# A change to a kernel

A Trainium2 kernel in raw Bass. Each change is traced through the code before it is run; then its result is given, and at the end why.

## The inputs

From the reference program:

~~~python
kernel_name = 'mk_adj_resnorm_d4_adj_r2_6266d7'
~~~

The reference program's inputs, by name, type and shape:

~~~text
x: float32 [64, 128, 256]
adj: float32 [128, 128]
L0_gnn_w3_w: float32 [256, 512]
L0_gnn_w3_b: float32 [256]
L0_gnn_u3_w: float32 [256, 256]
L0_gnn_u3_b: float32 [256]
L0_gnn_w4_w: float32 [256, 512]
L0_gnn_w4_b: float32 [256]
L0_gnn_w5_w: float32 [256, 512]
L0_gnn_w5_b: float32 [256]
L0_gnn_u5_w: float32 [256, 256]
L0_gnn_u5_b: float32 [256]
L1_gnn_Wq: float32 [256, 256]
L1_gnn_Wk: float32 [256, 256]
L1_gnn_Wv: float32 [256, 256]
L2_gnn_w_qkv: float32 [256, 768]
L2_gnn_w_proj: float32 [256, 256]
L2_gnn_b_proj: float32 [256]
L2_gnn_ln_gamma: float32 [256]
L2_gnn_ln_beta: float32 [256]
L3_gnn_W: float32 [256, 256]
L3_gnn_a: float32 [512, 1]
L3_gnn_beta: float32 [1]
~~~

## The kernel

This version passes the check below. Parts that the changes do not touch are left out, as marked.

~~~python
import concourse.bass as bass
from concourse import mybir
from contextlib import ExitStack
F32 = mybir.dt.float32
F16 = mybir.dt.float16
ALU = mybir.AluOpType
ACT = mybir.ActivationFunctionType
AX = mybir.AxisListType
B, N, D, H = 64, 128, 256, 8
P = 128
GB = 4
NG = B // GB
T = GB * N
KC = D // P
HD = D // H
HC = P // HD
ITERS = 3
EPS = 1e-5
# ... lines 19 to 23 left out
def gru_steps(more):
    out = []
    for it in range(ITERS):
        for s in GRU_STEPS:
# ... lines 28 to 37 stand in the diff
    t += [("score", 0), ("score", 1), ("score", 2), ("score", 3)]
    for b in range(GB):
# ... lines 40 to 63 stand in the diff
        self.per_group, self.step = per_group, step
        self.base = base
    def setup(self, eng):
        eng.sem_inc(self.sem, self.base)
    def at(self, g, k):
        return (g * self.per_group + k) * self.step + self.base
def build(nc, x, adj, w3_w, w3_b, u3_w, u3_b, w4_w, w4_b, w5_w, w5_b, u5_w, u5_b, Wq, Wk, Wv,
          w_qkv, w_proj, b_proj, ln_gamma, ln_beta, W3l, a3l, beta3l, out):
    ctx = ExitStack()
    with ctx:
        def sb(name, shape, dt=F32):
            return ctx.enter_context(nc.sbuf_tensor(name, shape, dt))
        def hilo(name, shape):
            return sb(name + "_hi", shape, F16), sb(name + "_lo", shape, F16)
        def sig(name, per_group, step=1, base=0):
            return Signal(ctx, nc, name, per_group, step, base)
# ... lines 80 to 82 left out
        half = sb("half", [P, 6 * GB])
        gru_bias = sb("gru_bias", [P, 3, KC])
# ... lines 85 to 89 left out
        WR, WZR, WH = hilo("WR", [P, KC, D]), hilo("WZR", [P, KC, D]), hilo("WH", [P, KC, D])
        UG, UH = hilo("UG", [P, KC, D]), hilo("UH", [P, KC, D])
# ... lines 92 to 96 left out
        hT = sb("hT", [P, KC, T])
        xT = sb("xT", [P, KC, T])
        hTs, hNs = hilo("hTs", [P, KC, T]), hilo("hNs", [P, GB, D])
# ... lines 100 to 110 stand in the diff
        u1 = sb("u1", [P, GB, D])
        junk = sb("junk", [P, N])
        norm2 = sb("norm2", [P, GB])
        q2s, k2s = hilo("q2s", [P, KC, T]), hilo("k2s", [P, KC, T])
        v2s = hilo("v2s", [P, GB, D])
        qst, kst = sb("qst", [3 * HD, H, T], F16), sb("kst", [3 * HD, H, T], F16)
        sm = sb("sm", [P, 2, HC * N])
        nmax = sb("nmax", [P, 2 * GB, HC])
        rsum = sb("rsum", [P, 2 * GB, HC])
        rinv = sb("rinv", [P, 2 * GB, HC])
# ... lines 121 to 139 stand in the diff
        def bank(name):
# ... lines 141 to 148 stand in the diff
        x_kept = sig("x_kept", 1)
        xT_ps, hT0 = sig("xT_ps", KC), sig("hT0", KC)
        hT_hi, hT_lo = sig("hT_hi", KC * ITERS), sig("hT_lo", KC * ITERS)
        hN_hi, hN_lo = sig("hN_hi", 2 * ITERS), sig("hN_lo", 2 * ITERS)
        a_ps, a_hi, a_lo = sig("a_ps", 6), sig("a_hi", 6), sig("a_lo", 6)
        r_ps, r_t, rh_f, rh_hi, rh_lo = (sig(n, 6) for n in ("r_ps", "r_t", "rh_f", "rh_hi", "rh_lo"))
# ... lines 155 to 164 stand in the diff
        q2_hi, q2_lo, k2_hi, k2_lo, v2_hi, v2_lo = (sig(n, 2) for n in
                                                    ("q2_hi", "q2_lo", "k2_hi", "k2_lo", "v2_hi", "v2_lo"))
        stacked = sig("stacked", 6 * HC, 16)
        sm_f, nmax_f, ex_f = sig("sm_f", 8), sig("nmax_f", 8), sig("ex_f", 8)
        pT_hi, pT_lo = sig("pT_hi", 8), sig("pT_lo", 8)
        rinv_f, o_f = sig("rinv_f", GB), sig("o_f", GB)
        oT_hi, oT_lo, proj_f = sig("oT_hi", 2), sig("oT_lo", 2), sig("proj_f", 2)
        base_f, baseo_f, y2_f = sig("base_f", 1), sig("baseo_f", 1), sig("y2_f", 1)
        h3_f, h3_hi, h3_lo, bh_f = sig("h3_f", GB), sig("h3_hi", 1), sig("h3_lo", 1), sig("bh_f", 1)
        presum_f, edge_f, enmax_f, eex_f, erinv_f = (sig("presum_f", 1), sig("edge_f", 2), sig("enmax_f", 1),
                                                    sig("eex_f", 1), sig("erinv_f", 1))
        a3_hi, a3_lo, g3_f, m3_f, e3_f, p3_f, y3_f = (sig("a3_hi", 1), sig("a3_lo", 1), sig("g3_f", GB, base=GB),
# ... lines 177 to 186 stand in the diff
        for b in range(GB):
            FREED["out1", b], FREED["head_out", b], FREED["h3", b] = (n2_f, b + 1), (o_f, b + 1), (h3_f, b + 1)
        for s in range(2 * GB):
# ... lines 190 to 200 stand in the diff
            eng.sem_inc(passed.sem, 1)
        stage = {}
        def staged(name, home, cols):
            stage[name] = home.rearrange("p a b -> p (a b)")[:, 0:KC * cols].rearrange("p (k d) -> p k d", k=KC)
# ... lines 205 to 212 stand in the diff
        wr_f, wzr_f, wh_f = o_n[:, 0:2, :], proj_o[:, 0:2, :], base2[:, 0:2, :]
        wa_f = sb("wa_f", [P, KC, 2])
        wa_t = ln_g[:, :, :]
# ... lines 216 to 220 left out
        WN = [(WQ2, qkv_home[:, :, 0:D], W_SCALE * HD ** -0.5), (WK2, qkv_home[:, :, D:2 * D], W_SCALE),
              (WV2, qkv_home[:, :, 2 * D:3 * D], W_SCALE), (WP2, stage["wp"], W_SCALE),
              ((WG[0][:, :, 0:D], WG[1][:, :, 0:D]), stage["wg"], W_SCALE),
              ((WG[0][:, :, D:D + 2], WG[1][:, :, D:D + 2]), wa_f, W_SCALE)]
        block = ctx.enter_context(nc.Block())
# ... lines 226 to 245 stand in the diff
            nc_dma += [(dst, src.rearrange("(k p) d -> p k d", p=P)) for dst, src in LOADS]
            nc_dma += [(qkv_home, w_qkv.rearrange("(k p) d -> p k d", p=P))]
# ... lines 248 to 253 left out
            with nc.allow_non_contiguous_dma("biases, one element per partition"):
# ... lines 255 to 257 left out
                for dst, src in nc_dma:
                    sp.dma_start(dst, src).then_inc(w_in.sem, 16)
            def load_x(g, first=False):
                if not first:
                    wait(sp, x_kept, g - 1, 1)
                    wait(sp, xT_ps, g - 1, KC)
                    wait(sp, hN_lo, g - 1, 2)
                sp.dma_start(x_in[:, :, :], x_of(g, x)).then_inc(x_loaded.sem, 16)
            def stack(g):
                for j in range(HC):
                    for dst, src, parts, lo_done in ((qst, q2s, (0, 0, 1), q2_lo), (kst, k2s, (0, 1, 0), k2_lo)):
                        if j == 0:
                            wait(sp, lo_done, g, 2)
                        for r, part in enumerate(parts):
# ... lines 272 to 289 stand in the diff
            pool.memset(ident[:, :], 0.0).then_inc(consts.sem, 1)
            pool.memset(half[:, :], -0.5).then_inc(consts.sem, 1)
            pool.wait_ge(consts.sem, 2)
            pool.affine_select(out=ident[:, :], in_=ident[:, :], compare_op=ALU.not_equal, fill=1.0, base=0,
                               pattern=[[-1, P]], channel_multiplier=1).then_inc(consts.sem, 1)
            pool.wait_ge(consts.sem, 3)
            def gru(step, it, g):
                k0 = KC * it
                h = xT if it == 0 else hT
                if step == "next_x":
                    for p in range(2):
                        ps = slice(2 * p, 2 * p + 2)
                        wait(pool, hN_hi, g + 1, p + 1)
                        pool.tensor_tensor(hNs[1][:, ps, :], x_in[:, ps, :], hNs[0][:, ps, :], ALU.subtract)\
                            .then_inc(hN_lo.sem, 1)
                    for c in range(KC):
                        wait(pool, hT_hi, g + 1, c + 1)
                        wait(pool, hT0, g + 1, c + 1)
                        pool.tensor_tensor(hTs[1][:, c, :], xT[:, c, :], hTs[0][:, c, :], ALU.subtract)\
                            .then_inc(hT_lo.sem, 1)
                if step == "gated":
                    for c in range(KC):
                        wait(pool, rh_hi, g, k0 + c + 1)
                        pool.tensor_tensor(rhs_[1][:, c, :], rh2[:, c, :], rhs_[0][:, c, :], ALU.subtract)\
                            .then_inc(rh_lo.sem, 1)
                if step == "candidate":
                    for c in range(KC):
                        wait(pool, c_t, g, k0 + c + 1)
                        pool.tensor_tensor(diff[:, c, :], cand[:, c, :], h[:, c, :], ALU.subtract)\
                            .then_inc(d_f.sem, 1)
                if step == "state" and it + 1 < ITERS:
                    for c in range(KC):
                        wait(pool, hT_hi, g, k0 + KC + c + 1)
                        pool.tensor_tensor(hTs[1][:, c, :], hT[:, c, :], hTs[0][:, c, :], ALU.subtract)\
# ... lines 324 to 335 stand in the diff
                                       vr[0][:, :, D:D + N], ALU.subtract).then_inc(rm_lo.sem, 1)
# ... lines 337 to 348 stand in the diff
                    wait(pool, h3_hi, g, 1)
                    pool.tensor_tensor(h3s[1][:, :, :], h3f[:, :, 0:D], h3s[0][:, :, :], ALU.subtract)\
                        .then_inc(h3_lo.sem, 1)
                    pool.tensor_scalar(bh[:, :, :], h3f[:, :, 0:D], beta_b[:, 0:1], 0.0, ALU.mult, ALU.add)\
                        .then_inc(bh_f.sem, 1)
                if step == "elu":
                    wait(pool, relu_f, g, 1)
                    pool.tensor_tensor(bh[:, :, :], bh[:, :, :], xs[2][:, :, :], ALU.add).then_inc(p3_f.sem, 1)
# ... lines 357 to 360 left out
        def _(pe):
            def mm3(dst, lhsT, rhs, first, last, again=False):
                pe.matmul(dst, lhsT[0], rhs[0], start=first, stop=False, skip_group_check=again)
                pe.matmul(dst, lhsT[0], rhs[1], start=False, stop=False, skip_group_check=again)
                return pe.matmul(dst, lhsT[1], rhs[0], start=False, stop=last, skip_group_check=again)
            def pair(t, *idx):
                return t[0][idx], t[1][idx]
            def project(dst, w, c, act, first, last, again=False):
                for k in range(KC):
                    r = mm3(dst, pair(w, slice(None), k, slice(c * P, (c + 1) * P)), pair(act, slice(None), k),
                            first and k == 0, last and k == KC - 1, again)
                return r
# ... lines 373 to 399 left out
            def gru(step, it, g):
                k0 = KC * it
# ... lines 402 to 408 stand in the diff
                        r.then_inc(xT_ps.sem, 1)
                if step == "spread":
                    if it == 0 and not (isinstance(g, int) and g == 0):
                        wait(pe, y0, g - 1, 2)
                    wait(pe, hN_lo, g, k0 + 2)
# ... lines 414 to 420 left out
                if step == "keep":
                    wait(pe, hT_lo, g, k0 + 2)
                    for c in range(KC):
                        project(SG[c][:, :], UG, c, hTs, True, False)
                if step == "reset":
                    wait(pe, a_lo, g, k0 + 2)
                    for c in range(KC):
# ... lines 428 to 434 stand in the diff
                        project(SG[c][:, :], WZR, c, aTs, False, True, again=True).then_inc(z_ps.sem, 1)
# ... lines 436 to 445 stand in the diff
                            r = pe.transpose(SA[b // 2][:, (b % 2) * D + c * P:(b % 2) * D + (c + 1) * P],
                                             hT[:, c, b * N:(b + 1) * N], ident[:, :])
# ... lines 448 to 459 stand in the diff
                free_bank(step, k, g)
# ... lines 461 to 467 stand in the diff
                    wait(pe, x_lo, g, 2 if step == "q1T" else 4)
                    r = project(t[:, :], dict(q1T=WQK, q2T=WQ2, k2T=WK2)[step], k, xTs, True, True)
# ... lines 470 to 508 left out
                elif step == "proj":
                    wait(pe, oT_lo, g, 2)
                    for b in range(2):
                        bb = 2 * k + b
                        for kk in range(KC):
# ... lines 514 to 522 stand in the diff
                    for b in range(GB):
                        r = pe.transpose(t[:, b * N:(b + 1) * N],
                                         h3f[:, b, D + 1:D + 2].broadcast_to([P, P]), ident[:, :])
                elif step == "attT":
                    wait(pe, eex_f, g, 1)
                    for b in range(GB):
                        r = pe.transpose(t[:, b * N:(b + 1) * N], eex[:, b * N:(b + 1) * N], ident[:, :])
                elif step == "out3":
                    wait(pe, a3_lo, g, 1)
                    wait(pe, h3_lo, g, 1)
# ... lines 533 to 539 stand in the diff
            def scaled(dst, src_, scale, done):
                act.activation(dst, src_, ACT.Copy, scale=scale).then_inc(done.sem, 1)
            for i, (dst, _, scale, cols) in enumerate(WT):
# ... lines 543 to 552 left out
            def gru(step, it, g):
                k0 = KC * it
                if step == "next_x":
                    if not (isinstance(g, int) and g == -1):
                        wait(act, a_ps, g, KC * ITERS)
# ... lines 558 to 561 left out
                    for c in range(KC):
                        wait(act, xT_ps, g + 1, c + 1)
                        act.activation(hTs[0][:, c, :], SA[c][:, :], ACT.Copy).then_inc(hT_hi.sem, 1)
                    for c in range(KC):
                        act.activation(xT[:, c, :], SA[c][:, :], ACT.Copy).then_inc(hT0.sem, 1)
# ... lines 567 to 570 left out
                if step == "spread":
                    for c in range(KC):
                        wait(act, a_ps, g, k0 + c + 1)
                        scaled(aTs[0][:, c, :], SA[c][:, :], 1 / ADJ_SCALE, a_hi)
                if step == "reset":
                    for c in range(KC):
                        wait(act, r_ps, g, k0 + c + 1)
                        act.activation(t_reset[:, c, :], SG[c][:, :], ACT.Tanh, bias=gru_bias[:, 0, c:c + 1],
                                       scale=0.5 / W_SCALE).then_inc(r_t.sem, 1)
                if step == "update":
                    for c in range(KC):
                        wait(act, z_ps, g, k0 + c + 1)
                        act.activation(t_update[:, c, :], SG[c][:, :], ACT.Tanh, bias=gru_bias[:, 1, c:c + 1],
                                       scale=0.5 / W_SCALE).then_inc(z_t.sem, 1)
# ... lines 585 to 591 stand in the diff
                        wait(act, h_new, g, k0 + c + 1)
                        act.activation(hTs[0][:, c, :], hT[:, c, :], ACT.Copy).then_inc(hT_hi.sem, 1)
                if step == "nodes" and it + 1 < ITERS:
                    for p in range(2):
                        wait(act, hN_ps, g, k0 + p + 1)
                        act.activation(hNs[0][:, 2 * p:2 * p + 2, :], SA[p][:, :].rearrange("p (b d) -> p b d", b=2),
                                       ACT.Copy).then_inc(hN_hi.sem, 1)
            def tail(step, k, g):
                if step in ("head_out", "proj", "out3"):
                    return
                if (step, k) in TILE:
                    t = tile(step, k)
# ... lines 604 to 611 stand in the diff
                    scaled(vr[0][:, pairs, 0:D], t[:, :].rearrange("p (b d) -> p b d", b=2), 1 / W_SCALE, v1_hi)
                elif step == "rel":
                    wait(act, rm_f, g, 1)
                    scaled(vr[0][:, :, D:D + N], rm[:, :].rearrange("p (b n) -> p b n", b=GB), 1.0, rm_hi)
                elif step == "out1":
                    act.activation(u1[:, k, :], t[:, 0:D], ACT.Copy).then_inc(u1_f.sem, 1)
# ... lines 618 to 623 left out
                elif step == "score":
                    wait(act, nmax_f, g, k + 1)
                    for j in range(HC):
                        r = act.activation(ex[:, k % 4, j * N:(j + 1) * N], sm[:, k % 2, j * N:(j + 1) * N], ACT.Exp,
                                           bias=nmax[:, k, j:j + 1], accum_out=rsum[:, k, j:j + 1])
# ... lines 629 to 637 left out
                elif step == "edge":
                    wait(act, h3_f, g, GB)
                    for b in range(GB):
                        r = act.activation(presum[:, b * N:(b + 1) * N], t[:, b * N:(b + 1) * N], ACT.Identity,
                                           bias=h3f[:, b, D:D + 1])
                    r.then_inc(presum_f.sem, 1)
                elif step == "edge_soft":
                    wait(act, enmax_f, g, 1)
                    for b in range(GB):
                        r = act.activation(eex[:, b * N:(b + 1) * N], edge[:, b * N:(b + 1) * N], ACT.Exp,
                                           bias=enmax[:, b:b + 1], accum_out=ersum[:, b:b + 1])
# ... lines 649 to 651 left out
                elif step == "elu":
                    wait(act, g3_f, g, GB)
                    act.activation(bh[:, :, :], g3[:, :, :], ACT.Relu).then_inc(relu_f.sem, 1)
                    wait(act, m3_f, g, 1)
                    act.activation(e3[:, :, :], m3[:, :, :], ACT.Exp).then_inc(e3_f.sem, 1)
            run_all(act, "act", gru, tail)
        @block.vector
        def _(dve):
            def low(dst, src_, scale, hi, done):
                dve.scalar_tensor_tensor(out=dst, in0=src_, scalar=scale, in1=hi, op0=ALU.mult, op1=ALU.subtract)\
                    .then_inc(done.sem, 1)
            g3_f.setup(dve)
            dve.wait_ge(w_in.sem, 16 * N_LOADS)
            count = 0
            def prepared(ins):
                nonlocal count
                count += 1
# ... lines 669 to 683 left out
                prepared(dve.tensor_tensor(wa_t[:, 2 * i:2 * i + 2, :], stage["wg"],
                                           a_bc[:, i:i + 1, :].broadcast_to([P, KC, D]), ALU.mult))
# ... lines 686 to 699 left out
            def gru(step, it, g):
                k0 = KC * it
                h = xT if it == 0 else hT
                if step == "spread":
                    for c in range(KC):
# ... lines 705 to 710 stand in the diff
                                                 op0=ALU.add, op1=ALU.mult).then_inc(rh_f.sem, 1)
                        wait(dve, rh_f, g, k0 + c + 1)
                        dve.tensor_copy(rhs_[0][:, c, :], rh2[:, c, :]).then_inc(rh_hi.sem, 1)
                if step == "blend":
# ... lines 715 to 724 stand in the diff
                        ps = slice(2 * p, 2 * p + 2)
                        t = SA[p][:, :].rearrange("p (b d) -> p b d", b=2)
                        if it + 1 < ITERS:
                            wait(dve, hN_hi, g, k0 + 2 + p + 1)
                            dve.tensor_tensor(hNs[1][:, ps, :], t, hNs[0][:, ps, :], ALU.subtract)\
                                .then_inc(hN_lo.sem, 1)
                        else:
# ... lines 732 to 760 stand in the diff
                    wait(dve, q1_hi, g, k + 1)
                    low(q1s[1][:, k, :], t[:, :], 1 / W_SCALE, q1s[0][:, k, :], q1_lo)
# ... lines 763 to 779 left out
                elif step == "mix1":
                    wait(dve, rn_f, g, 1)
                    for b in range(GB):
                        dve.scalar_tensor_tensor(out=y[:, b, :], in0=u1[:, b, :], scalar=rstd[:, 5, b:b + 1],
                                                 in1=xs[0][:, b, :], op0=ALU.mult, op1=ALU.add).then_inc(y1_f.sem, 1)
# ... lines 785 to 811 left out
                elif step == "head_out":
# ... lines 813 to 817 left out
                    dve.tensor_tensor(o_n[:, k, :].rearrange("p (h d) -> p h d", h=H),
                                      t[:, 0:D].rearrange("p (h d) -> p h d", h=H), ri, ALU.mult).then_inc(o_f.sem, 1)
                elif step == "oT":
# ... lines 821 to 835 stand in the diff
                elif step == "edge_soft":
                    wait(dve, presum_f, g, 1)
                    ev = edge[:, :].rearrange("p (b m) -> p b m", b=GB)
                    ab = adj_n[:, :].rearrange("p (a n) -> p a n", a=1).broadcast_to([P, GB, N])
                    dve.scalar_tensor_tensor(out=edge[:, :], in0=presum[:, :], scalar=SLOPE, in1=presum[:, :],
                                             op0=ALU.mult, op1=ALU.max).then_inc(edge_f.sem, 1)
                    wait(dve, edge_f, g, 1)
                    dve.tensor_tensor(ev, ev, ab, ALU.mult).then_inc(edge_f.sem, 1)
# ... lines 844 to 846 left out
                elif step == "attT":
                    wait(dve, eex_f, g, 1)
                    dve.reciprocal(erinv[:, :], ersum[:, :]).then_inc(erinv_f.sem, 1)
                    wait(dve, a3_hi, g, 1)
                    low(aT3[1][:, :, :], t[:, :].rearrange("p (b n) -> p b n", b=GB), 1.0, aT3[0][:, :, :], a3_lo)
                elif step == "out3":
# ... lines 853 to 855 left out
                    for b in range(2):
                        bb = 2 * k + b
                        dve.scalar_tensor_tensor(out=g3[:, bb, :], in0=t[:, b * D:(b + 1) * D],
                                                 scalar=erinv[:, bb:bb + 1], in1=bh[:, bb, :],
                                                 op0=ALU.mult, op1=ALU.add).then_inc(g3_f.sem, 1)
                elif step == "elu":
                    wait(dve, g3_f, g, GB)
# ... lines 863 to 869 stand in the diff
        'L0_gnn_w5_w', 'L0_gnn_w5_b', 'L0_gnn_u5_w', 'L0_gnn_u5_b', 'L1_gnn_Wq', 'L1_gnn_Wk', 'L1_gnn_Wv',
        'L2_gnn_w_qkv', 'L2_gnn_w_proj', 'L2_gnn_b_proj', 'L2_gnn_ln_gamma', 'L2_gnn_ln_beta',
        'L3_gnn_W', 'L3_gnn_a', 'L3_gnn_beta']
def kernel(**inputs):
# ... lines 874 to 879 left out
    for name in _INS:
        a = _np.ascontiguousarray(inputs[name])
        arrays[f"in_{name}"] = a
        args.append(nc.dram_tensor(f"in_{name}", a.shape, _mybir.dt.from_np(a.dtype), kind="ExternalInput").ap())
    args.append(nc.dram_tensor("out_x", (B, N, D), F32, kind="ExternalOutput").ap())
# ... lines 885 to 887 left out
~~~

## The check

Each version is built for the chip and then run in the instruction-level simulator with its race detector on. The run must end, and the outputs must be finite and agree with the reference within bounds. A version can fail by a data race, a semaphore race, a deadlock, NaN or inf, wrong values, a read of memory that it has not written, or a refusal by the build. The simulator fills memory that was never written with NaN and refuses most reads of bytes that still belong to an earlier tile.

## Change 1, to the kernel above

~~~diff
--- before.py
+++ after.py
@@ -28,10 +28,10 @@
             out.append(("gru", s, it))
             if s == "fresh" and it == 0:
                 out.append(("gru", "x_keep", it))
-            if s == "gated" and it == ITERS - 1 and more:
+            if s == "candidate" and it == ITERS - 1 and more:
                 out.append(("gru", "next_x", it))
     return out
-def tail_steps():
+def att_steps():
     t = [("ln", 0), ("ln_out", 0), ("x1T", 0), ("x1T", 1), ("q1T", 0), ("q1T", 1), ("v1", 0), ("v1", 1), ("rel", 0)]
     t += [("out1", b) for b in range(GB)] + [("mix1", 0), ("ln", 1), ("ln_out", 1)]
     t += [("x2T", 0), ("x2T", 1), ("q2T", 0), ("q2T", 1), ("k2T", 0), ("k2T", 1), ("v2", 0), ("v2", 1)]
@@ -40,24 +40,25 @@
         t += [("probT", 2 * b), ("probT", 2 * b + 1), ("head_out", b)]
         if b + 2 < GB:
             t += [("score", 2 * b + 4), ("score", 2 * b + 5)]
-    t += [("oT", 0), ("oT", 1), ("proj", 0), ("proj", 1), ("ln", 2), ("ln_out", 2), ("mix2", 0), ("ln", 3), ("ln_out", 3)]
-    t += [("x3T", 0), ("x3T", 1)] + [("h3", b) for b in range(GB)]
+    t += [("oT", 0), ("oT", 1), ("proj", 0), ("proj", 1)]
+    return [("att",) + s for s in t]
+def end_steps():
+    t = [("ln", 2), ("ln_out", 2), ("mix2", 0), ("ln", 3), ("ln_out", 3), ("x3T", 0), ("x3T", 1)]
+    t += [("h3", b) for b in range(GB)]
     t += [("edge", 0), ("edge_soft", 0), ("attT", 0), ("out3", 0), ("out3", 1), ("elu", 0), ("ln", 4), ("ln_out", 4)]
-    return [("tail",) + s for s in t]
+    return [("end",) + s for s in t]
 NO_TILE = ("ln", "ln_out", "mix1", "mix2", "edge_soft", "elu")
-PE_TILES = [s[1:] for s in tail_steps() if s[1] not in NO_TILE]
-GRU_N = len(gru_steps(True))
-MERGE = {e: [round(len(tail_steps()) * (i + 1) / GRU_N) for i in range(GRU_N)]
-         for e in ("pe", "act", "dve", "pool")}
-def body_order(engine, more=True):
-    tail, out, taken = tail_steps(), [], 0
-    full = gru_steps(True)
-    for s, n in zip(full, MERGE[engine]):
-        if more or s[1] != "next_x":
-            out.append(s)
-        out += tail[taken:n]
-        taken = max(taken, n)
-    return out + tail[taken:]
+ATT_TILES = [s[1:] for s in att_steps() if s[1] not in NO_TILE]
+END_TILES = [s[1:] for s in end_steps() if s[1] not in NO_TILE]
+def _default():
+    n = dict(g=len(gru_steps(True)), a=len(att_steps()), e=len(end_steps()))
+    return "".join(c for _, c in sorted([((i + 0.5) / n[c], c) for c in "age" for i in range(n[c])]))
+MERGE = {e: _default() for e in ("pe", "act", "dve", "pool")}
+def body_order(engine, streams):
+    steps = {"g": gru_steps(True), "a": att_steps(), "e": end_steps()}
+    out = [steps[c].pop(0) for c in MERGE[engine]]
+    assert not any(steps.values())
+    return [s for s in out if s[0] in streams]
 class Signal:
     def __init__(self, ctx, nc, name, per_group, step=1, base=0):
         self.sem = ctx.enter_context(nc.semaphore(name))
@@ -100,11 +101,12 @@
         aTs, rhs_ = hilo("aTs", [P, KC, T]), hilo("rhTs", [P, KC, T])
         t_reset, t_update = sb("t_reset", [P, KC, T]), sb("t_update", [P, KC, T])
         cand, rh2 = sb("cand", [P, KC, T]), sb("rh2", [P, KC, T])
-        diff, step_ = sb("diff", [P, KC, T]), sb("step", [P, KC, T])
+        diff = sb("diff", [P, KC, T])
         gru_out = rh2[:, :, :].rearrange("p c t -> p (c t)").rearrange("p (b d) -> p b d", b=GB)
         y = sb("y", [P, GB, D])
-        xs = [sb("x1", [P, GB, D]), sb("x2", [P, GB, D]), sb("x3", [P, GB, D]), sb("x4", [P, GB, D])]
-        xTs = hilo("xTs", [P, KC, T])
+        y_end = sb("y_end", [P, GB, D])
+        xs = [sb("x1", [P, GB, D]), sb("x2", [P, GB, D]), sb("x3", [P, GB, D]), y_end]
+        xTs, x3Ts = hilo("xTs", [P, KC, T]), hilo("x3Ts", [P, KC, T])
         q1s = hilo("q1s", [P, KC, T])
         vr = hilo("vr", [P, GB, D + N])
         rm = sb("rm", [P, T])
@@ -121,19 +123,20 @@
         ex = sb("ex", [P, 4, HC * N])
         pTs = hilo("pTs", [P, 2, H, N])
         o_n = sb("o_n", [P, GB, D])
-        oTs = hilo("oTs", [P, KC, T])
+        oTs = q1s
         proj_o = sb("proj_o", [P, GB, D])
         base2 = sb("base2", [P, GB, D])
-        ln_o = u1
+        ln_o = sb("ln_o", [P, GB, D])
         ln_g = sb("ln_g", [P, GB, D])
         h3f = sb("h3f", [P, GB, D + 2])
         h3s = hilo("h3s", [P, GB, D])
-        presum, edge = sm[:, 0, :], sm[:, 1, :]
+        flat_o = ln_o[:, :, :].rearrange("p b d -> p (b d)")
+        presum, edge = flat_o[:, 0:T], flat_o[:, T:2 * T]
         enmax, ersum, erinv = sb("enmax", [P, GB]), sb("ersum", [P, GB]), sb("erinv", [P, GB])
-        eex = ex[:, 0, :]
+        eex = ln_g[:, :, :].rearrange("p b d -> p (b d)")[:, 0:T]
         aT3 = hilo("aT3", [P, GB, N])
-        bh = o_n
-        g3, m3, e3 = proj_o, ln_g, u1
+        bh = base2
+        g3, m3, e3 = y_end, ln_g, ln_o
         stats = sb("stats", [P, 5, GB, 6])
         meanvar = sb("meanvar", [P, 5, GB, 2])
         vareps, rstd = sb("vareps", [P, 6, GB]), sb("rstd", [P, 6, GB])
@@ -141,8 +144,8 @@
             return ctx.enter_context(nc.psum_tensor(name, [P, 512], F32))
         SA = [bank(f"SA{i}") for i in range(2)]
         SG = [bank(f"SG{i}") for i in range(2)]
-        SC = [bank(f"SC{i}") for i in range(2)]
         ST = [bank(f"ST{i}") for i in range(2)]
+        SE = [bank(f"SE{i}") for i in range(2)]
         w_in, consts = sig("w_in", 0, 16), sig("consts", 0)
         prep, wps, whi, wlo = sig("prep", 0), sig("wps", 0), sig("whi", 0), sig("wlo", 0)
         x_loaded = sig("x_loaded", 1, 16)
@@ -155,10 +158,15 @@
         z_ps, z_t, c_ps, c_t = (sig(n, 6) for n in ("z_ps", "z_t", "c_ps", "c_t"))
         d_f, u_f, h_new, hN_ps = (sig(n, 6) for n in ("d_f", "u_f", "h_new", "hN_ps"))
         y0 = sig("y0", 2)
-        tile_ps = sig("tile_ps", len(PE_TILES))
-        ln_stats, ln_aggr, ln_ve, ln_rstd, ln_out = (sig("ln_stats", 20), sig("ln_aggr", 20), sig("ln_ve", 5),
-                                                     sig("ln_rstd", 5), sig("ln_out", 20))
-        x_hi, x_lo = sig("x_hi", 3 * KC), sig("x_lo", 3 * KC)
+        tile_ps, etile_ps = sig("tile_ps", len(ATT_TILES)), sig("etile_ps", len(END_TILES))
+        LN_NAMES = (("ln_stats", GB), ("ln_aggr", GB), ("ln_ve", 1), ("ln_rstd", 1), ("ln_out", GB))
+        ln_att = {n: sig("att_" + n, 2 * c) for n, c in LN_NAMES}
+        ln_end = {n: sig("end_" + n, 3 * c) for n, c in LN_NAMES}
+        def ln_sig(name, k):
+            s = (ln_att if k < 2 else ln_end)[name]
+            return s, (k if k < 2 else k - 2) * s.per_group // (2 if k < 2 else 3)
+        x_hi, x_lo = sig("x_hi", 2 * KC), sig("x_lo", 2 * KC)
+        x3_hi, x3_lo = sig("x3_hi", KC), sig("x3_lo", KC)
         q1_hi, q1_lo, v1_hi, v1_lo = (sig(n, 2) for n in ("q1_hi", "q1_lo", "v1_hi", "v1_lo"))
         rm_f, rm_hi, rm_lo = (sig(n, 1) for n in ("rm_f", "rm_hi", "rm_lo"))
         u1_f, n2_f, rn_f, y1_f = sig("u1_f", GB), sig("n2_f", GB), sig("rn_f", 1), sig("y1_f", GB)
@@ -177,10 +185,10 @@
                                                       sig("m3_f", 1), sig("e3_f", 1), sig("p3_f", 1), sig("y3_f", 1))
         relu_f, lng_f = sig("relu_f", 1), sig("lng_f", 1)
         stored = sig("stored", 1, 16, base=16)
-        TILE = {name: i for i, name in enumerate(PE_TILES)}
+        TILE = {name: i for tiles in (ATT_TILES, END_TILES) for i, name in enumerate(tiles)}
         FREED = {}
         for c in range(2):
-            FREED["x1T", c], FREED["x2T", c], FREED["x3T", c] = (x_lo, c + 1), (x_lo, c + 3), (x_lo, c + 5)
+            FREED["x1T", c], FREED["x2T", c], FREED["x3T", c] = (x_lo, c + 1), (x_lo, c + 3), (x3_lo, c + 1)
             FREED["q1T", c], FREED["v1", c] = (q1_lo, c + 1), (v1_lo, c + 1)
             FREED["q2T", c], FREED["k2T", c], FREED["v2", c] = (q2_lo, c + 1), (k2_lo, c + 1), (v2_lo, c + 1)
             FREED["oT", c], FREED["proj", c], FREED["out3", c] = (oT_lo, c + 1), (proj_f, c + 1), (g3_f, 2 * c + 2)
@@ -190,11 +198,14 @@
             FREED["score", s], FREED["probT", s] = (sm_f, s + 1), (pT_lo, s + 1)
         FREED["rel", 0], FREED["edge", 0], FREED["attT", 0] = (rm_f, 1), (presum_f, 1), (a3_lo, 1)
         def tile(name, k):
-            return ST[TILE[name, k] % 2]
+            return (ST if (name, k) in ATT_TILES else SE)[TILE[name, k] % 2]
         def tile_full(eng, g, name, k):
-            eng.wait_ge(tile_ps.sem, tile_ps.at(g, TILE[name, k] + 1))
+            s = tile_ps if (name, k) in ATT_TILES else etile_ps
+            eng.wait_ge(s.sem, s.at(g, TILE[name, k] + 1))
         def wait(eng, s, g, k):
             eng.wait_ge(s.sem, s.at(g, k))
+        def first(g):
+            return isinstance(g, int) and g == 0
         passed = sig("passed", 0)
         def gate(eng, s, g, k):
             wait(eng, s, g, k)
@@ -205,8 +216,8 @@
             return stage[name]
         LOADS = [(staged("w3", t_reset, 2 * D), w3_w), (staged("w4", t_update, 2 * D), w4_w),
                  (staged("w5", cand, 2 * D), w5_w), (staged("u3", rh2, D), u3_w), (staged("u5", diff, D), u5_w),
-                 (staged("Wq", step_, D), Wq), (staged("Wk", xs[0], D), Wk), (staged("Wv", xs[1], D), Wv),
-                 (staged("wp", xs[3], D), w_proj), (staged("wg", y, D), W3l)]
+                 (staged("Wq", y_end, D), Wq), (staged("Wk", xs[0], D), Wk), (staged("Wv", xs[1], D), Wv),
+                 (staged("wp", h3f, D), w_proj), (staged("wg", y, D), W3l)]
         qkv_home = ex[:, :, :].rearrange("p a b -> p (a b)")[:, 0:KC * 3 * D].rearrange("p (k d) -> p k d", k=KC)
         a_bc = u1[:, 0:2, :]
         bias_in = sb("bias_in", [P, 5, KC])
@@ -226,20 +237,22 @@
         def x_of(g, src):
             return src[bass.ds(g * GB, GB)].rearrange("b n d -> n b d")
         def run_all(eng, name, gru, tail):
-            def body(g, more):
-                for kind, step, k in body_order(name, more):
-                    if kind == "gru":
-                        gru(step, k, g + 1)
-                    else:
+            def body(g, streams, more=True):
+                for kind, step, k in body_order(name, streams):
+                    if kind == "gru" and (more or step != "next_x"):
+                        gru(step, k, g + 2)
+                    if kind == "att":
+                        tail(step, k, g + 1)
+                    if kind == "end":
                         tail(step, k, g)
             gru("next_x", 0, -1)
-            for _, step, it in gru_steps(True):
-                gru(step, it, 0)
-            with eng.Fori(0, NG - 2) as g:
-                body(g, True)
-            body(NG - 2, False)
-            for _, step, k in tail_steps():
-                tail(step, k, NG - 1)
+            body(-2, ("gru",))
+            body(-1, ("gru", "att"))
+            with eng.Fori(0, NG - 3) as g:
+                body(g, ("gru", "att", "end"))
+            body(NG - 3, ("gru", "att", "end"), more=False)
+            body(NG - 2, ("att", "end"))
+            body(NG - 1, ("end",))
         @block.sync
         def _(sp):
             nc_dma = [(adj_n[:, :], adj)]
@@ -272,18 +285,21 @@
                             d = dst[HD * r:HD * (r + 1), :, :].rearrange("p (c j) t -> p c j t", j=HC)[:, :, j, :]
                             sp.dma_start(d, src[part][HD * j:HD * (j + 1), :, :]).then_inc(stacked.sem, 16)
             def store(g):
-                wait(sp, ln_out, g, 20)
+                wait(sp, ln_end["ln_out"], g, 3 * GB)
                 sp.dma_start(x_of(g, out), xs[3][:, :, :]).then_inc(stored.sem, 16)
             stored.setup(sp)
             load_x(0, first=True)
             load_x(1)
-            with sp.Fori(0, NG - 2) as g:
-                load_x(g + 2)
-                stack(g)
+            load_x(2)
+            stack(0)
+            with sp.Fori(0, NG - 3) as g:
+                load_x(g + 3)
+                stack(g + 1)
                 store(g)
-            for g in (NG - 2, NG - 1):
-                stack(g)
+            for g in (NG - 3, NG - 2):
+                stack(g + 1)
                 store(g)
+            store(NG - 1)
             wait(sp, stored, NG - 1, 1)
         @block.gpsimd
         def _(pool):
@@ -324,12 +340,16 @@
                             .then_inc(hT_lo.sem, 1)
             def tail(step, k, g):
                 if step == "ln":
-                    wait(pool, ln_ve, g, k + 1)
-                    pool.tensor_tensor(rstd[:, k, :], vareps[:, k, :], half[:, 0:GB], ALU.pow).then_inc(ln_rstd.sem, 1)
-                if step == "q2T" and k == 0:
-                    wait(pool, ln_out, g, 8)
+                    s, n = ln_sig("ln_ve", k)
+                    wait(pool, s, g, n + 1)
+                    pool.tensor_tensor(rstd[:, k, :], vareps[:, k, :], half[:, 0:GB], ALU.pow)\
+                        .then_inc(ln_sig("ln_rstd", k)[0].sem, 1)
+                if step == "ln" and k == 2:
                     lb = lnbeta_b[:, :].rearrange("p (a d) -> p a d", a=1).broadcast_to([P, GB, D])
                     pool.tensor_tensor(base2[:, :, :], xs[1][:, :, :], lb, ALU.add).then_inc(base_f.sem, 1)
+                    wait(pool, proj_f, g, 2)
+                    wait(pool, base_f, g, 1)
+                    pool.tensor_tensor(base2[:, :, :], base2[:, :, :], proj_o[:, :, :], ALU.add).then_inc(baseo_f.sem, 1)
                 if step == "rel":
                     wait(pool, rm_hi, g, 1)
                     pool.tensor_tensor(vr[1][:, :, D:D + N], rm[:, :].rearrange("p (b n) -> p b n", b=GB),
@@ -337,12 +357,8 @@
                 if step == "mix1":
                     wait(pool, n2_f, g, GB)
                     pool.tensor_tensor(rstd[:, 5, :], norm2[:, :], half[:, 0:GB], ALU.pow).then_inc(rn_f.sem, 1)
-                if step == "ln" and k == 2:
-                    wait(pool, proj_f, g, 2)
-                    wait(pool, base_f, g, 1)
-                    pool.tensor_tensor(base2[:, :, :], base2[:, :, :], proj_o[:, :, :], ALU.add).then_inc(baseo_f.sem, 1)
                 if step == "ln_out" and k == 2:
-                    wait(pool, ln_out, g, 12)
+                    wait(pool, ln_end["ln_out"], g, GB)
                     gb = gamma_b[:, :].rearrange("p (a d) -> p a d", a=1).broadcast_to([P, GB, D])
                     pool.tensor_tensor(ln_g[:, :, :], ln_o[:, :, :], gb, ALU.mult).then_inc(lng_f.sem, 1)
                 if step == "edge":
@@ -402,7 +418,7 @@
                 if step == "next_x":
                     wait(pe, x_loaded, g + 1, 1)
                     if not (isinstance(g, int) and g == -1):
-                        wait(pe, a_lo, g, KC * ITERS)
+                        wait(pe, c_t, g, KC * ITERS)
                     for c in range(KC):
                         for b in range(GB):
                             r = pe.transpose(SA[c][:, b * N:(b + 1) * N], x_in[:, b, c * P:(c + 1) * P], ident[:, :])
@@ -428,7 +444,7 @@
                         project(SG[c][:, :], WR, c, aTs, False, True).then_inc(r_ps.sem, 1)
                 if step == "fresh":
                     for c in range(KC):
-                        project(SC[c][:, :], WH, c, aTs, True, False)
+                        project(SA[c][:, :], WH, c, aTs, True, False)
                 if step == "update":
                     for c in range(KC):
                         wait(pe, r_t, g, k0 + c + 1)
@@ -436,10 +452,11 @@
                 if step == "candidate":
                     wait(pe, rh_lo, g, k0 + 2)
                     for c in range(KC):
-                        project(SC[c][:, :], UH, c, rhs_, False, True).then_inc(c_ps.sem, 1)
+                        project(SA[c][:, :], UH, c, rhs_, False, True).then_inc(c_ps.sem, 1)
                 if step == "nodes":
                     if it + 1 == ITERS and not (isinstance(g, int) and g == NG - 1):
                         wait(pe, hT0, g + 1, KC)
+                    wait(pe, c_t, g, k0 + KC)
                     for c in range(KC):
                         wait(pe, h_new, g, k0 + c + 1)
                         for b in range(GB):
@@ -448,12 +465,13 @@
                             if c == KC - 1 and b % 2:
                                 r.then_inc(hN_ps.sem, 1)
             def free_bank(name, k, g):
-                i = TILE[name, k]
+                tiles, i = ATT_TILES if (name, k) in ATT_TILES else END_TILES, TILE[name, k]
                 if i >= 2:
-                    s, n = FREED[PE_TILES[i - 2]]
+                    s, n = FREED[tiles[i - 2]]
                     wait(pe, s, g, n)
-                else:
-                    wait(pe, g3_f, g - 1, GB)
+                elif tiles is END_TILES or not first(g):
+                    s, n = FREED[tiles[max(j for j in range(len(tiles)) if j % 2 == i)]]
+                    wait(pe, s, g - 1, n)
             def tail(step, k, g):
                 if (step, k) not in TILE:
                     return
@@ -461,7 +479,8 @@
                 t = tile(step, k)
                 if step in ("x1T", "x2T", "x3T"):
                     layer = int(step[1]) - 1
-                    wait(pe, ln_out, g, GB * (1, 2, 4)[layer])
+                    s, n = ln_sig("ln_out", (0, 1, 3)[layer])
+                    wait(pe, s, g, n + GB)
                     for b in range(GB):
                         r = pe.transpose(t[:, b * N:(b + 1) * N], xs[layer][:, b, k * P:(k + 1) * P], ident[:, :])
                 elif step in ("q1T", "q2T", "k2T"):
@@ -514,9 +533,9 @@
                             r = mm3(t[:, b * D:(b + 1) * D], pair(oTs, slice(None), kk, slice(bb * N, (bb + 1) * N)),
                                     pair(WP2, slice(None), kk), kk == 0, kk == KC - 1)
                 elif step == "h3":
-                    wait(pe, x_lo, g, 6)
+                    wait(pe, x3_lo, g, 2)
                     for kk in range(KC):
-                        r = mm3(t[:, 0:D + 2], pair(xTs, slice(None), kk, slice(k * N, (k + 1) * N)),
+                        r = mm3(t[:, 0:D + 2], pair(x3Ts, slice(None), kk, slice(k * N, (k + 1) * N)),
                                 pair(WG, slice(None), kk), kk == 0, kk == KC - 1)
                 elif step == "edge":
                     wait(pe, h3_f, g, GB)
@@ -533,7 +552,7 @@
                     for b in range(2):
                         bb = 2 * k + b
                         r = mm3(t[:, b * D:(b + 1) * D], pair(aT3, slice(None), bb), pair(h3s, slice(None), bb), True, True)
-                r.then_inc(tile_ps.sem, 1)
+                r.then_inc((tile_ps if (step, k) in ATT_TILES else etile_ps).sem, 1)
             run_all(pe, "pe", gru, tail)
         @block.scalar
         def _(act):
@@ -585,7 +604,7 @@
                 if step == "candidate":
                     for c in range(KC):
                         wait(act, c_ps, g, k0 + c + 1)
-                        act.activation(cand[:, c, :], SC[c][:, :], ACT.Tanh, bias=gru_bias[:, 2, c:c + 1],
+                        act.activation(cand[:, c, :], SA[c][:, :], ACT.Tanh, bias=gru_bias[:, 2, c:c + 1],
                                        scale=1 / W_SCALE).then_inc(c_t.sem, 1)
                 if step == "state" and it + 1 < ITERS:
                     for c in range(KC):
@@ -604,8 +623,10 @@
                     if step not in ("rel", "score"):
                         tile_full(act, g, step, k)
                 pairs = slice(2 * k, 2 * k + 2)
-                if step in ("x1T", "x2T", "x3T"):
+                if step in ("x1T", "x2T"):
                     scaled(xTs[0][:, k, :], t[:, :], 1.0, x_hi)
+                elif step == "x3T":
+                    scaled(x3Ts[0][:, k, :], t[:, :], 1.0, x3_hi)
                 elif step == "q1T":
                     scaled(q1s[0][:, k, :], t[:, :], 1 / W_SCALE, q1_hi)
                 elif step == "v1":
@@ -705,6 +726,8 @@
                         wait(dve, a_hi, g, k0 + c + 1)
                         low(aTs[1][:, c, :], SA[c][:, :], 1 / ADJ_SCALE, aTs[0][:, c, :], a_lo)
                 if step == "gated":
+                    if it == 0 and not first(g):
+                        wait(dve, ln_att["ln_out"], g - 1, GB)
                     for c in range(KC):
                         wait(dve, r_t, g, k0 + c + 1)
                         dve.scalar_tensor_tensor(out=rh2[:, c, :], in0=t_reset[:, c, :], scalar=1.0, in1=h[:, c, :],
@@ -715,10 +738,10 @@
                     for c in range(KC):
                         wait(dve, d_f, g, k0 + c + 1)
                         wait(dve, z_t, g, k0 + c + 1)
-                        dve.scalar_tensor_tensor(out=step_[:, c, :], in0=t_update[:, c, :], scalar=1.0,
+                        dve.scalar_tensor_tensor(out=diff[:, c, :], in0=t_update[:, c, :], scalar=1.0,
                                                  in1=diff[:, c, :], op0=ALU.add, op1=ALU.mult).then_inc(u_f.sem, 1)
                         wait(dve, u_f, g, k0 + c + 1)
-                        dve.scalar_tensor_tensor(out=hT[:, c, :], in0=step_[:, c, :], scalar=0.5, in1=h[:, c, :],
+                        dve.scalar_tensor_tensor(out=hT[:, c, :], in0=diff[:, c, :], scalar=0.5, in1=h[:, c, :],
                                                  op0=ALU.mult, op1=ALU.add).then_inc(h_new.sem, 1)
                 if step == "nodes":
                     for p in range(2):
@@ -732,29 +755,36 @@
                             wait(dve, x_kept, g, 1)
                             wait(dve, hN_ps, g, k0 + p + 1)
                             dve.tensor_tensor(gru_out[:, ps, :], t, x_keep[:, ps, :], ALU.add).then_inc(y0.sem, 1)
-            norm_of = ((gru_out, xs[0]), (y, xs[1]), (proj_o, ln_o), (y, xs[2]), (y, xs[3]))
+            norm_of = ((gru_out, xs[0]), (y, xs[1]), (proj_o, ln_o), (y_end, xs[2]), (y_end, xs[3]))
             norm_in = ((y0, 2), (y1_f, GB), (proj_f, 2), (y2_f, 1), (y3_f, 1))
             def tail(step, k, g):
                 t = tile(step, k) if (step, k) in TILE else None
                 pairs = slice(2 * k, 2 * k + 2)
                 if step == "ln":
                     wait(dve, norm_in[k][0], g, norm_in[k][1])
-                    for b in range(GB):
-                        dve.bn_stats(out=stats[:, k, b, :], in_=norm_of[k][0][:, b, :]).then_inc(ln_stats.sem, 1)
-                    gate(dve, ln_stats, g, GB * k + GB)
-                    for b in range(GB):
-                        dve.bn_aggr(out=meanvar[:, k, b, :], in_=stats[:, k, b, :]).then_inc(ln_aggr.sem, 1)
-                    wait(dve, ln_aggr, g, GB * k + GB)
-                    dve.tensor_scalar(vareps[:, k, :], meanvar[:, k, :, 1], EPS, None, ALU.add).then_inc(ln_ve.sem, 1)
+                    st, n = ln_sig("ln_stats", k)
+                    for b in range(GB):
+                        dve.bn_stats(out=stats[:, k, b, :], in_=norm_of[k][0][:, b, :]).then_inc(st.sem, 1)
+                    gate(dve, st, g, n + GB)
+                    ag, n = ln_sig("ln_aggr", k)
+                    for b in range(GB):
+                        dve.bn_aggr(out=meanvar[:, k, b, :], in_=stats[:, k, b, :]).then_inc(ag.sem, 1)
+                    wait(dve, ag, g, n + GB)
+                    dve.tensor_scalar(vareps[:, k, :], meanvar[:, k, :, 1], EPS, None, ALU.add)\
+                        .then_inc(ln_sig("ln_ve", k)[0].sem, 1)
                 elif step == "ln_out":
-                    if k == 4:
-                        wait(dve, stored, g - 1, 1)
-                    wait(dve, ln_rstd, g, k + 1)
+                    if k == 1 and not first(g):
+                        wait(dve, base_f, g - 1, 1)
+                    s, n = ln_sig("ln_rstd", k)
+                    wait(dve, s, g, n + 1)
                     src_, dst = norm_of[k]
                     for b in range(GB):
                         dve.tensor_scalar(dst[:, b, :], src_[:, b, :], meanvar[:, k, b, 0:1], rstd[:, k, b:b + 1],
-                                          ALU.subtract, ALU.mult).then_inc(ln_out.sem, 1)
-                elif step in ("x1T", "x2T", "x3T"):
+                                          ALU.subtract, ALU.mult).then_inc(ln_sig("ln_out", k)[0].sem, 1)
+                elif step == "x3T":
+                    wait(dve, x3_hi, g, k + 1)
+                    low(x3Ts[1][:, k, :], t[:, :], 1.0, x3Ts[0][:, k, :], x3_lo)
+                elif step in ("x1T", "x2T"):
                     wait(dve, x_hi, g, 2 * (int(step[1]) - 1) + k + 1)
                     low(xTs[1][:, k, :], t[:, :], 1.0, xTs[0][:, k, :], x_lo)
                 elif step == "q1T":
@@ -821,15 +851,19 @@
                     wait(dve, oT_hi, g, k + 1)
                     low(oTs[1][:, k, :], t[:, :], 1.0, oTs[0][:, k, :], oT_lo)
                 elif step == "proj":
+                    if not first(g):
+                        wait(dve, baseo_f, g - 1, 1)
+                        wait(dve, ln_end["ln_out"], g - 1, GB)
                     tile_full(dve, g, step, k)
                     bb = bproj_b[:, :].rearrange("p (a d) -> p a d", a=1).broadcast_to([P, 2, D])
                     dve.scalar_tensor_tensor(out=proj_o[:, pairs, :], in0=t[:, :].rearrange("p (b d) -> p b d", b=2),
                                              scalar=1 / W_SCALE, in1=bb, op0=ALU.mult, op1=ALU.add)\
                         .then_inc(proj_f.sem, 1)
                 elif step == "mix2":
+                    wait(dve, stored, g - 1, 1)
                     wait(dve, lng_f, g, 1)
                     wait(dve, baseo_f, g, 1)
-                    dve.tensor_tensor(y[:, :, :], ln_g[:, :, :], base2[:, :, :], ALU.add).then_inc(y2_f.sem, 1)
+                    dve.tensor_tensor(y_end[:, :, :], ln_g[:, :, :], base2[:, :, :], ALU.add).then_inc(y2_f.sem, 1)
                 elif step == "edge":
                     wait(dve, h3_f, g, GB)
                     dve.tensor_copy(h3s[0][:, :, :], h3f[:, :, 0:D]).then_inc(h3_hi.sem, 1)
@@ -863,7 +897,7 @@
                     dve.tensor_scalar(m3[:, :, :], g3[:, :, :], 0.0, None, ALU.min).then_inc(m3_f.sem, 1)
                     wait(dve, p3_f, g, 1)
                     wait(dve, e3_f, g, 1)
-                    dve.scalar_tensor_tensor(out=y[:, :, :], in0=e3[:, :, :], scalar=-1.0, in1=bh[:, :, :],
+                    dve.scalar_tensor_tensor(out=y_end[:, :, :], in0=e3[:, :, :], scalar=-1.0, in1=bh[:, :, :],
                                              op0=ALU.add, op1=ALU.add).then_inc(y3_f.sem, 1)
             run_all(dve, "dve", gru, tail)
 _INS = ['x', 'adj', 'L0_gnn_w3_w', 'L0_gnn_w3_b', 'L0_gnn_u3_w', 'L0_gnn_u3_b', 'L0_gnn_w4_w', 'L0_gnn_w4_b',
~~~

### Trace

1. Hunks in order.
 - The step lists split into `att_steps`, `end_steps` and the gru list. `next_x` moves from after "gated" to after "candidate". `MERGE` becomes one string used by all engines.
 - `step_`, `x4` and the separate `oTs` go (`oTs = q1s`). `y_end`, `x3Ts` and a separate `ln_o` come.
 - `presum` and `edge` move into `ln_o`, `eex` into `ln_g`, `bh` into `base2`, and `g3` and `xs[3]` into `y_end`.
 - Banks `SC` go and `SE` come. `etile_ps`, `ln_att`, `ln_end`, `x3_hi` and `x3_lo` are added.
 - `FREED`, `tile` and `tile_full` choose by list. Staging uses `y_end` and `h3f`.
 - `run_all` runs gru on g+2, att on g+1, end on g. SP loads three ahead and stacks g+1.
 - The base2 ops move into pool's "ln" k=2. Fresh and candidate use SA. Blend is in place in `diff`. Waits are added at "nodes", "gated", "ln_out" 1, "proj" and "mix2".

2. Space. `step_`, `x4` and `oTs` each release 4 KiB per partition; `y_end`, `ln_o` and `x3Ts` each take 4 KiB. Net growth is zero. PSUM holds SA, SG, ST, SE: eight banks, which the Trainium skill gives as the PSUM total. About 100 semaphores lie under the 256 on the core, of which some are reserved.

3. Group coverage. `body(-2)` runs gru 0, and `body(-1)` gru 1 and att 0. The loop g=0..NG-4 runs gru g+2 up to NG-2. `body(NG-3)` runs gru NG-1 without `next_x`. The last bodies finish att NG-1, end NG-2 and end NG-1. SP loads 0, 1, 2, then g+3 up to NG-1; stacks are 0, then 1..NG-1; stores are 0..NG-1. All match.

4. Can SP block the engines? `load_x(g+3)` waits for `x_kept` of g+2, early in gru of body g. `stack(g+1)` follows, and scores come in the middle of att. `load_x(2)` before `stack(0)` needs `x_kept(1)`, it 0 of `body(-1)`, long before att 0 scores. No cycle appears.

5. SA now holds fresh plus candidate. Can anything overwrite the open sum? Before fresh, reset has `wait(pe, a_lo, g, k0 + 2)`, and a_lo waits for a_hi, so both readers of the spread result are finished. GRU_STEPS itself is left out, but fresh reads aTs without a wait, so it relies on following reset. Between fresh and candidate there is no other SA writer, and `next_x` now stands after candidate.

6. After candidate, act reads SA into `cand` with c_t. `next_x` waits `c_t, g, KC * ITERS`, i.e. 6. "nodes" waits `c_t, g, k0 + KC`, and at the last it also hT0 of g+1, which follows act's second read of SA. Next spread waits hN_lo, and for it 0 `y0, g - 1, 2`. Every SA reuse has its reader's signal ahead of it.

7. hTs at `next_x`: act writes hTs[0] after xT_ps. The Trainium skill states that matmuls start and complete in program order, so it-2 keep has read hTs by then. xT is read only as h at it 0, already past. `diff` in place: blend waits u_f, then increments h_new. Pool's next write of diff waits c_t of the next iteration, which lies behind nodes, which waits h_new.

8. ATT tiles: 11 up to out1, 8 up to v2, 8 scores, 8 probT, 4 head_out, 2 oT, 2 proj: 43, an odd number. Does bank parity slip at the group border? `TILE` restarts at 0, so tile 0 (ST0) follows tile 42 (proj 1), and tile 1 (ST1) follows tile 41 (proj 0). `max(j ... j % 2 == i)` gives exactly 42 and 41, hence proj_f 2 and 1 of g-1. The border wait picks the right owner.

9. END tiles: 10. Tile 0 waits out3 0 (g3_f, 2), tile 1 out3 1 (g3_f, 4). At g=0 in the loop `at(-1, 2)` = (-4+2)+4 = 2 and `at(-1, 4)` = 4. `g3_f.setup(dve)` supplies 4, so trip 0 passes.

10. LN indices. `ln_sig("ln_out", 1)` gives 1*8//2 = 4; for k=3, 1*12//3 = 4; k=4 gives 8. x3T waits 4+4 = 8, and store waits 12. x_hi for x2T: 2*1+k+1 = 3, 4 of 4. Counts agree.

11. `rh2` holds gru_out, read by att of the previous group while gru advances. "gated" at it 0 has `wait(dve, ln_att["ln_out"], g - 1, GB)`. In the merge, ln_out 0 is second of 48 att steps (about 0.03), and gated it 0 falls later (about 0.11, GRU_STEPS being hidden). The wait closes the hazard without pointing forward.

12. `xs[1]`: pool reads it at end "ln" 2, without the removed `wait(pool, ln_out, g, 8)`. Does anything still order that read? ln_out 1 is awaited by PE x2T; x_lo, q2T, scores, oT, proj and proj_f follow, and dve ln 2 waits proj_f before ln_ve, which pool waits. The order survives by that chain. The reverse is `wait(dve, base_f, g - 1, 1)` at ln_out 1, att position 0.32 against end position 0.03.

13. `proj_o`: dve writes at proj after `baseo_f, g - 1, 1` and `ln_end["ln_out"], g - 1, GB`; bn_stats precede that ln_out through ln_rstd. All three readers are covered.

14. `base2`/`bh`: pool's bh write waits h3_hi, behind mix2's read of base2. The next group's base2 write waits ln_ve, behind ln 4's wait for y3_f on dve, the last reader of bh.

15. `ln_o`: presum is written after h3_f, behind lng_f through mix2. edge is read by act before eex_f; e3 comes after m3_f, behind out3. `ln_g`: eex comes after mix2; PE attT reads it before out3, and m3 follows g3_f. The next lng write waits for a new ln_out on dve, behind e3_f. eex has 512 columns, as needed.

16. `y_end`: mix2 first has `wait(dve, stored, g - 1, 1)`; at g=0 that is 16, the base. ln_out 3 consumes y_end before x3T, and g3 follows. y3 overwrites g3 after p3_f (behind relu_f) and e3_f (behind m3_f). ln_out 4 is exact in-place and element by element; statistics are finished by then. Store waits 12.

17. `oTs = q1s`: act's oT write follows tile_full of oT, after rel's PE read. The next q1T write follows its own tile, behind proj on PE, and proj waited oT_lo. `xTs` and `x3Ts` have separate signals.

18. The lines that use the weights staged in `y_end` and `h3f` are partly hidden. Their sizes (512 columns against 1024 and 1032) fit, and the first later writes come in end 0, well after preparation.

19. All engines share one merge, and each new wait points to an earlier step or an earlier body, so no wait cycle was found. Riskiest is pool's `xs[1]` read without its own wait, closed by `wait(dve, norm_in[k][0], g, norm_in[k][1])` feeding ln_ve; next is the SA sharing, closed by the c_t waits. No fault was met; the forecast is a pass.

Verdict before the run: it passes the check (chance of passing: 82 in 100).

### Result

The version passed the check.

## Why change 1 passed

A near version failed with a data race:

~~~text
PsumBankConflict: PSUM bank conflict (core 0): PE WRITE(SA1) and the earlier Activation READ(SA1) both use PSUM bank 1, partitions 0-31, and nothing orders them: the earlier instruction is Activation instruction #29 and engine PE is only synchronized with Activation instructions through #28.
Prior Instruction I-4002 : ACT Activation wait:S[c_ps]>=2 out=[dt.float32@cand_set+512:[[1024, 128], [1, 512]]] in=[dt.float32@SA1_set:[[512, 128], [1, 512]], dt.float32@gru_bias_set+5:[[6, 128], [1, 1]], 0.0625, 0] func=ActivationFunctionType.Tanh  update:S[c_t]++1
[cut]
~~~

From that version to this one:

~~~diff
--- before.py
+++ after.py
@@ -182,5 +182,5 @@
         presum_f, edge_f, enmax_f, eex_f, erinv_f = (sig("presum_f", 1), sig("edge_f", 2), sig("enmax_f", 1),
                                                     sig("eex_f", 1), sig("erinv_f", 1))
-        a3_hi, a3_lo, g3_f, m3_f, e3_f, p3_f, y3_f = (sig("a3_hi", 1), sig("a3_lo", 1), sig("g3_f", GB),
+        a3_hi, a3_lo, g3_f, m3_f, e3_f, p3_f, y3_f = (sig("a3_hi", 1), sig("a3_lo", 1), sig("g3_f", GB, base=GB),
                                                       sig("m3_f", 1), sig("e3_f", 1), sig("p3_f", 1), sig("y3_f", 1))
         relu_f, lng_f = sig("relu_f", 1), sig("lng_f", 1)
@@ -457,4 +457,5 @@
                     if it + 1 == ITERS and not (isinstance(g, int) and g == NG - 1):
                         wait(pe, hT0, g + 1, KC)
+                    wait(pe, c_t, g, k0 + KC)
                     for c in range(KC):
                         wait(pe, h_new, g, k0 + c + 1)
@@ -469,5 +470,5 @@
                     s, n = FREED[tiles[i - 2]]
                     wait(pe, s, g, n)
-                elif not first(g):
+                elif tiles is END_TILES or not first(g):
                     s, n = FREED[tiles[max(j for j in range(len(tiles)) if j % 2 == i)]]
                     wait(pe, s, g - 1, n)
@@ -681,4 +682,5 @@
                 dve.scalar_tensor_tensor(out=dst, in0=src_, scalar=scale, in1=hi, op0=ALU.mult, op1=ALU.subtract)\
                     .then_inc(done.sem, 1)
+            g3_f.setup(dve)
             dve.wait_ge(w_in.sem, 16 * N_LOADS)
             count = 0
~~~

Fresh and candidate now accumulate in `SA`, which "nodes" then overwrites with transposes. It could most easily break at `SA1`. In "nodes", PE waits `h_new` for c = 0, then transposes all four b into `SA[b // 2]`, so b = 2 and 3 write `SA1`. That `h_new` count proves only that act's first tanh is done (`c_t`, `d_f`, `u_f`, `h_new` for chunk 0). The second tanh may still be reading `SA1`. The line `wait(pe, c_t, g, k0 + KC)` requires both tanhs.

The near version lacked it. Its message names PE WRITE(SA1) against Activation READ(SA1): the prior instruction is I-4002, a tanh with `wait:S[c_ps]>=2` that writes `cand` at +512, so chunk 1. PE was synchronized only through #28, the reader is #29.

The `hT0` wait gives cover only in the last iteration, and not for group NG-1. Before the change, candidate sat in `SC`, so "nodes" never met that reader.

The rule is from the message and the PSUM page of the Trainium skill: two engines must not touch one bank and quadrant unordered; the page says a collision raises an error and corrupts reads. A chip run of the near version: not run.

The trace in hindsight. One clause of step 7 is false: `xT` is not read only as `h` at it 0, because pool's `next_x` also reads it for `hT_lo`. That read is past too, since "keep" at it 0 waits `hT_lo` on PE before the next `next_x`, so the conclusion holds. Step 6 decided it: it quotes the "nodes" wait on `c_t` as the line that keeps PE behind act's reads. It did not work out why `h_new` alone is too weak (chunk 0's signal lets PE write `SA1`), and step 19 ranked `xs[1]` above this sharing. The recounts hold: 43 and 10 tiles, 48 att steps, `g3_f` values 2 and 4, `stored` 16. Steps 5 and 11 rested partly on the left-out `GRU_STEPS`, step 18 on hidden lines that use the staged weights. The pass settles those doubts for the simulator, not for the chip.

To carry over. When an accumulator moves into a bank that a later chunked loop overwrites, check for each bank written that the wait proves that bank's last reader finished; a signal for chunk 0 does not cover a write into chunk 1's bank.
